# A change to a kernel

A Trainium2 kernel in Tile. Each change is traced through the code before it is run; then its result is given, and at the end why.

## The inputs

From the reference program:

~~~python
kernel_name = 'mk_sandwich_d2_jaxref_r8_bb7b89'
~~~

The reference program's inputs, by name, type and shape:

~~~text
L0_attn_hidden_states: float32 [4, 512, 256]
L0_attn_in_proj_w: float32 [4640, 256]
L0_attn_z_bias: float32 [256]
L0_attn_conv_w: float32 [4352, 4]
L0_attn_conv_b: float32 [4352]
L0_attn_D: float32 [32]
L0_attn_out_proj_w: float32 [256, 256]
L0_attn_norm1_w: float32 [256]
L0_attn_norm2_w: float32 [256]
L0_attn_gate_w: float32 [1024, 256]
L0_attn_up_w: float32 [1024, 256]
L0_attn_down_w: float32 [256, 1024]
L0_ffn_w_router: float32 [256, 8]
L0_ffn_w_fc: float32 [8, 256, 256]
L0_ffn_w_proj: float32 [8, 256, 256]
L1_attn_in_proj_w: float32 [512, 256]
L1_attn_gate_proj_w: float32 [512, 256]
L1_attn_out_proj_w: float32 [256, 512]
L1_attn_conv_weight: float32 [512, 4]
L1_attn_conv_bias: float32 [512]
L1_attn_dt_w: float32 [8, 64]
L1_attn_dt_b: float32 [8]
L1_attn_A_log: float32 [8, 64]
L1_attn_B: float32 [8, 64]
L1_attn_C: float32 [8, 64]
L1_attn_D: float32 [8, 64]
L1_ffn_gate: float32 [8, 256]
L1_ffn_expert_bias: float32 [8]
L1_ffn_w1: float32 [8, 128, 256]
L1_ffn_w2: float32 [8, 256, 128]
L1_ffn_w3: float32 [8, 128, 256]
L1_ffn_shared_w1: float32 [128, 256]
L1_ffn_shared_w2: float32 [256, 128]
L1_ffn_shared_w3: float32 [128, 256]
~~~

## The kernel

This version passes the check below. Parts that the changes do not touch are left out, as marked.

~~~python
from contextlib import ExitStack
import concourse.bass as bass
import concourse.tile as tile
from concourse import mybir
from concourse.masks import make_identity
from concourse._compat import with_exitstack
F32 = mybir.dt.float32
BF16 = mybir.dt.bfloat16
AF = mybir.ActivationFunctionType
ALU = mybir.AluOpType
AX = mybir.AxisListType
PSUM = bass.MemoryType.PSUM
B, L, DM = 4, 512, 256
P = 128
NC = L // P
NH = 32
NG = 8
EPS = 1e-5
NEG = -1e30
COLS = [
    ("norm1", 2), ("norm2", 2), ("zb", 2), ("cw", 34 * 4), ("cb", 34), ("D0", 2),
    ("cw1", 16), ("cb1", 4), ("alog", 4), ("B1", 4), ("C1", 4), ("D1", 4),
]
OFF, _o = {}, 0
for _n, _w in COLS:
    OFF[_n] = _o
    _o += _w
NCOL = _o
@with_exitstack
def tile_layers(
# ... lines 31 to 39 left out
    w_router: bass.AP,
    w_fc: bass.AP,
    w_proj: bass.AP,
    w1_in: bass.AP,
    w1_gate: bass.AP,
# ... lines 45 to 56 left out
):
    nc = tc.nc
    V, S, G, T = nc.vector, nc.scalar, nc.gpsimd, nc.tensor
    base = ctx.enter_context(tc.tile_pool(name="base", bufs=1))
    small = ctx.enter_context(tc.tile_pool(name="small", bufs=2))
    banks = [None]
    held = {"pj": 3, "cb": 2, "df": 2, "y": 1}
    def ps(tag, n=1):
        bufs = 1 if n > 1 or tag in ("yA", "yB") else min(held[tag], 2 if banks[0].name == "psum0" else 9)
        return banks[0].tile([P, n * 512], F32, tag=tag, name=f"ps_{tag}", bufs=bufs)
    xs = []
    for b in range(B):
        xt = base.tile([P, NC, DM], F32, tag=f"x{b}", name=f"x{b}")
        xs.append(xt)
    nc.sync.dma_start(out=xs[0], in_=x_in[0].rearrange("(c p) d -> p c d", p=P))
    col = base.tile([P, NCOL], F32, tag="col", name="col")
    nc.sync.dma_start(out=col, in_=cols)
    def cv(name, i=0):
        return col[:, OFF[name] + i : OFF[name] + i + 1]
    ident = base.tile([P, P], F32, tag="ident", name="ident")
    make_identity(nc, ident)
    nhalf = base.tile([P, NC], F32, tag="nhalf", name="nhalf")
    G.memset(nhalf, -0.5)
    rev = base.tile([P, 8], F32, tag="rev", name="rev")
    for i in range(8):
        G.memset(rev[:, i : i + 1], float(8 - i))
    def stats(src):
        st = small.tile([P, NC, 6], F32, tag="st", name="st")
        mv = small.tile([P, NC, 2], F32, tag="mv", name="mv")
        for c in range(NC):
            V.bn_stats(st[:, c, :], src[:, c, :])
            V.bn_aggr(mv[:, c, :], st[:, c, :])
        return mv
    def rsqrt(src, tag):
        ve = small.tile([P, NC], F32, tag=tag + "e", name=tag + "e")
        V.tensor_scalar_add(ve, src, EPS)
        r = small.tile([P, NC], F32, tag=tag, name=tag)
        G.tensor_tensor(r, ve, nhalf, ALU.pow)
        return r
    def norm_to(dst, src, mv, r, c):
        V.tensor_scalar(dst, src, mv[:, c, 0:1], r[:, c : c + 1], ALU.subtract, ALU.mult)
    def transposed(dst, tiles, scale=None):
        for k in range(2):
            p = ps("pj")
            for c in range(NC):
                T.transpose(p[:, c * P : (c + 1) * P], tiles[c][:, k * P : (k + 1) * P], ident)
            if scale is None:
                S.copy(dst[:, k, :], p)
            else:
                S.activation(dst[:, k, :], p, AF.Copy, scale=scale(k))
    def layernorm_T(pool, b):
        mv = stats(xs[b])
        r = rsqrt(mv[:, :, 1], "rs")
        xn = pool.tile([P, NC, DM], F32, tag="n4", name="xn", bufs=3)
        for c in range(NC):
            norm_to(xn[:, c, :], xs[b][:, c, :], mv, r, c)
        xT = pool.tile([P, 2, L], F32, tag="xT", name="xT", bufs=2)
        transposed(xT, [xn[:, c, :] for c in range(NC)])
        return xT
    def add_layernorm(pool, b, r_sb):
        mv = stats(r_sb)
        r = rsqrt(mv[:, :, 1], "rs")
        for c in range(NC):
            o = pool.tile([P, DM], F32, tag="lno", name="lno", bufs=2)
            norm_to(o, r_sb[:, c, :], mv, r, c)
            V.tensor_tensor(xs[b][:, c, :], xs[b][:, c, :], o, ALU.add)
    def conv(dst, p, w, bias):
        S.activation(dst, p, AF.Identity, bias=bias, scale=w(3))
        for s in (1, 2, 3):
            V.scalar_tensor_tensor(dst[:, s:], p[:, : L - s], w(3 - s), dst[:, s:], ALU.mult, ALU.add)
    def log1p_exp(pool, z_ps, shape, tag, bias=None):
        e = pool.tile(shape, F32, tag=tag + "e", name=tag + "e", bufs=1)
        if bias is None:
            S.activation(e, z_ps, AF.Abs)
        else:
            S.activation(e, z_ps, AF.Abs, bias=bias)
        S.activation(e, e, AF.Exp, scale=-1.0)
        u = pool.tile(shape, F32, tag=tag + "u", name=tag + "u", bufs=1)
        V.tensor_scalar_add(u, e, 1.0)
        d = pool.tile(shape, F32, tag=tag + "d", name=tag + "d", bufs=1)
        V.scalar_tensor_tensor(d, u, -1.0, e, ALU.add, ALU.subtract)
        S.activation(u, u, AF.Ln)
        V.tensor_tensor(u, u, d, ALU.subtract)
        return u
    def top1(l, pool, tag):
        shape = [P, NC, 8]
        m = pool.tile([P, NC], F32, tag=tag + "m", name=tag + "m")
        V.tensor_reduce(m, l, AX.X, ALU.max)
        r = pool.tile(shape, F32, tag=tag + "r", name=tag + "r")
        V.tensor_tensor(r, l, m.unsqueeze(2).to_broadcast(shape), ALU.is_equal)
        V.tensor_tensor(r, r, rev.unsqueeze(1).to_broadcast(shape), ALU.mult)
        q = pool.tile([P, NC], F32, tag=tag + "q", name=tag + "q")
        V.tensor_reduce(q, r, AX.X, ALU.max)
        V.tensor_tensor(r, r, q.unsqueeze(2).to_broadcast(shape), ALU.is_equal)
        return m, r
    def top2(l, pool):
        m1, o1 = top1(l, pool, "ta")
        l2 = pool.tile([P, NC, 8], F32, tag="tl", name="tl")
        V.scalar_tensor_tensor(l2, o1, -3e38, l, ALU.mult, ALU.add)
        m2, o2 = top1(l2, pool, "tb")
        return m1, o1, m2, o2
    def router(xT, w):
        p = ps("pj")
        lg = p[:, : NC * 8].rearrange("p (c e) -> p c e", e=8)
        for c in range(NC):
            for k in range(2):
                T.matmul(lg[:, c, :], xT[:, k, c * P : (c + 1) * P], w[:, k, :], start=(k == 0), stop=(k == 1))
        return lg
    def weights_T(wt, pool):
        p = ps("pj")
        for c in range(NC):
            T.transpose(p[:8, c * P : (c + 1) * P], wt[:, c, :], ident)
        wT = pool.tile([8, L], F32, tag="wT", name="wT", bufs=2)
        S.copy(wT, p[:8, :])
        return wT
    def rows(pt):
        return pt.rearrange("p (c d) -> p c d", d=DM)
    h1s = [base.tile([P, NC, DM], F32, tag=f"h{b}", name=f"h{b}") for b in range(B)]
    ffw = base.tile([P, 2, 1024], F32, tag="ffg", name="ffg")
    ffu = base.tile([P, 2, 1024], F32, tag="ffu", name="ffu")
    ffd = base.tile([P, 8, DM], F32, tag="ffd", name="ffd")
    with ExitStack() as c1:
        w0 = c1.enter_context(tc.tile_pool(name="w0", bufs=1))
        wk = c1.enter_context(tc.tile_pool(name="wk0", bufs=1))
        banks[0] = c1.enter_context(tc.tile_pool(name="psum0", bufs=1, space=PSUM))
        win = w0.tile([P, 2, 4640], F32, tag="win", name="win")
        def load_win(a, z):
            nc.sync.dma_start(out=win[:, :, a:z], in_=w_in[:, :, a:z])
        load_win(0, 512)
        load_win(4608, 4640)
        for b in range(1, B):
            nc.scalar.dma_start(out=xs[b], in_=x_in[b].rearrange("(c p) d -> p c d", p=P))
        for g in range(NG):
            load_win(512 + g * 256, 768 + g * 256)
            load_win(2560 + g * 256, 2816 + g * 256)
        wo = w0.tile([P, 2, DM], F32, tag="wo", name="wo")
        nc.sync.dma_start(out=wo, in_=w_out)
        nc.sync.dma_start(out=ffw, in_=w_gate)
        nc.sync.dma_start(out=ffu, in_=w_up)
        nc.sync.dma_start(out=ffd, in_=w_down)
        tri_u = w0.tile([P, P], F32, tag="tri_u", name="tri_u")
        G.memset(tri_u, 1.0)
        G.affine_select(out=tri_u, in_=tri_u, compare_op=ALU.is_ge, fill=0.0, base=0,
                        pattern=[[1, P]], channel_multiplier=-1)
        tri_s = w0.tile([P, P], F32, tag="tri_s", name="tri_s")
        G.memset(tri_s, 1.0)
        G.affine_select(out=tri_s, in_=tri_s, compare_op=ALU.is_gt, fill=0.0, base=0,
                        pattern=[[-1, P]], channel_multiplier=1)
        ones = w0.tile([P, P], F32, tag="ones", name="ones")
        G.memset(ones, 1.0)
        maskb = w0.tile([P, P], BF16, tag="maskb", name="maskb")
        G.memset(maskb, 0.0)
        G.affine_select(out=maskb, in_=maskb, compare_op=ALU.is_ge, fill=NEG, base=0,
                        pattern=[[1, P]], channel_multiplier=-1)
        identb = w0.tile([P, P], BF16, tag="identb", name="identb")
        V.tensor_copy(identb, ident)
        bdm = w0.tile([P, 4, 8], F32, tag="bdm", name="bdm")
# ... lines 214 to 217 left out
        St = w0.tile([P, 16, P], F32, tag="St", name="St")
        G.memset(St, 1.0)
        G.affine_select(out=St[0:64], in_=St[0:64], compare_op=ALU.is_equal, fill=0.0, base=0,
                        pattern=[[-1, 16], [0, P]], channel_multiplier=1)
        G.affine_select(out=St[64:128], in_=St[64:128], compare_op=ALU.is_equal, fill=0.0, base=-16,
                        pattern=[[-1, 16], [0, P]], channel_multiplier=1)
        alP = w0.tile([P, NC, 100], F32, tag="alP", name="alP")
# ... lines 225 to 228 left out
        selE = w0.tile([32, 2, P], F32, tag="selE", name="selE")
# ... lines 230 to 233 left out
        xz = w0.tile([P, 2, NC, 4, 4, 32], F32, tag="xz", name="xz")
        G.memset(xz, 0.0)
        Hz = []
        for m in range(4):
            z = w0.tile([P, 3, 4, 32], F32, tag=f"Hz{m}", name=f"Hz{m}")
            G.memset(z, 0.0)
            Hz.append(z)
        eA = w0.tile([P, 2, 4, 4, 8, 3], F32, tag="eA", name="eA")
        G.memset(eA, 0.0)
        for b in range(B):
# ... lines 244 to 247 left out
            q = small.tile([P, NC], F32, tag="q", name="q")
# ... lines 249 to 253 left out
            for c in range(NC):
                norm_to(h0[:, c, :], x[:, c, :], mv, r, c)
                u = wk.tile([P, DM], F32, tag="u", name="u", bufs=4)
                norm_to(u, x[:, c, :], mv, r2, c)
                us.append(u)
            uT = wk.tile([P, 2, L], F32, tag="uT", name="uT", bufs=2)
            transposed(uT, us, lambda k: cv("norm1", k))
            def proj(col0, n=P):
                p = ps("pj")
                for k in range(2):
                    T.matmul(p[:n, :], win[:, k, col0 : col0 + n], uT[:, k, :], start=(k == 0), stop=(k == 1))
                return p
            p = ps("pj")
# ... lines 267 to 272 left out
            al = wk.tile([P, NC, NH], F32, tag="al", name="al", bufs=1)
# ... lines 274 to 280 left out
            p = ps("pj")
            for i, m in enumerate((tri_u, tri_s, ones)):
                T.matmul(p[:, i * P : (i + 1) * P], m, alf, start=True, stop=True)
            ee = wk.tile([P, 3, NC, NH], F32, tag="ee", name="ee", bufs=1)
            S.activation(ee.rearrange("p a c h -> p (a c h)"), p[:, : 3 * P], AF.Exp)
            p = ps("pj")
            for c in range(NC):
                T.matmul(p[:100, c * P : (c + 1) * P], alP[:, c, :], tri_u, start=True, stop=True)
            Mv = wk.tile([P, L], F32, tag="Mv", name="Mv", bufs=2)
# ... lines 290 to 299 left out
            ebT = wk.tile([P, 2, L], F32, tag="ebT", name="ebT", bufs=1)
            for k in range(2):
                p = ps("pj")
                T.matmul(p, selE[:, k, :], Mv[0:32, :], start=True, stop=True)
                S.activation(ebT[:, k, :], p, AF.Exp)
            zT = wk.tile([P, 2, L], F32, tag="zT", name="zT")
# ... lines 306 to 308 left out
            xcT = wk.tile([P, 2, L], F32, tag="xcT", name="xcT")
            xd = wk.tile([P, 2, 3, 16, 8], F32, tag="xd", name="xd")
# ... lines 311 to 313 left out
                p = ps("pj")
# ... lines 315 to 322 left out
            def load_pair(pr):
                BT = wk.tile([P, L], F32, tag="BT", name="BT", bufs=4)
                m = 2 + pr
                conv(BT, proj(512 + pr * P), lambda t: cv("cw", m * 4 + t), cv("cb", m))
                CT = wk.tile([P, L], F32, tag="CT", name="CT", bufs=4)
                m2 = 18 + pr
                conv(CT, proj(2560 + pr * P), lambda t: cv("cw", m2 * 4 + t), cv("cb", m2))
                p = ps("pj")
                for c in range(3):
                    T.transpose(p[:, c * P : (c + 1) * P], BT[:, c * P : (c + 1) * P], ident)
                bt = wk.tile([P, 3, P], F32, tag="bt", name="bt", bufs=3)
                S.copy(bt.rearrange("p c d -> p (c d)"), p[:, : 3 * P])
                return BT, CT, bt
            def scores(pair, BT, CT):
                df, cb = ps("df", 2), ps("cb", 2)
# ... lines 338 to 348 left out
                sc = wk.tile([P, 2 * L], F32, tag="sc", name="sc", bufs=3)
# ... lines 350 to 352 left out
            def states(k, m, pairs):
                p = ps("pj")
# ... lines 355 to 360 left out
                H = wk.tile([P, 4, 8, 3], F32, tag="H", name="H", bufs=2)
# ... lines 362 to 365 left out
            gT = wk.tile([P, 2, L], F32, tag="gT", name="gT")
            order = [(k, m) for k in range(2) for m in range(4)]
            nxt = [load_pair(0), load_pair(1)]
            for g, (k, m) in enumerate(order):
                cur = nxt
                if m == 0:
                    yA, yB = ps("yA"), ps("yB")
                scs = [scores(k * 8 + i * 4 + m, cur[i][0], cur[i][1]) for i in range(2)]
                states(k, m, cur)
                if g + 1 < NG:
                    nxt = [load_pair(2 * g + 2), load_pair(2 * g + 3)]
                for c in range(NC):
                    for q in range(4):
                        T.matmul(yA[q * 32 : (q + 1) * 32, c * P : (c + 1) * P], xz[:, k, c, q, m, :],
                                 scs[q // 2][:, (q % 2) * L + c * P : (q % 2) * L + (c + 1) * P],
                                 start=(m == 0 and c == 0), stop=(m == 3 and c == 3), skip_group_check=True)
                for c in range(1, NC):
                    for q in range(4):
                        T.matmul(yB[q * 32 : (q + 1) * 32, c * P : (c + 1) * P], Hz[m][:, c - 1, q, :],
                                 cur[q // 2][1][:, c * P : (c + 1) * P],
                                 start=(m == 0 and c == 1), stop=(m == 3 and c == 3), skip_group_check=True)
                if m == 3:
                    V.scalar_tensor_tensor(gT[:, k, :], xcT[:, k, :], cv("D0", k), yA, ALU.mult, ALU.add)
                    V.tensor_tensor(ebT[:, k, P:], ebT[:, k, P:], yB[:, P:], ALU.mult)
                    G.tensor_tensor(gT[:, k, P:], gT[:, k, P:], ebT[:, k, P:], ALU.add)
                    G.tensor_tensor(gT[:, k, :], gT[:, k, :], zT[:, k, :], ALU.mult)
            for c2 in range(2):
                p = ps("pj")
                for i in range(2):
                    c = c2 * 2 + i
                    for k in range(2):
                        T.matmul(p[:, i * DM : (i + 1) * DM], gT[:, k, c * P : (c + 1) * P], wo[:, k, :],
                                 start=(k == 0), stop=(k == 1))
                V.tensor_tensor(h0[:, c2 * 2 : c2 * 2 + 2, :], h0[:, c2 * 2 : c2 * 2 + 2, :], rows(p), ALU.add)
    def store(b):
        nc.sync.dma_start(out=out[b].rearrange("(c p) d -> p c d", p=P), in_=xs[b])
    w2 = ctx.enter_context(tc.tile_pool(name="w2", bufs=1))
    wk = ctx.enter_context(tc.tile_pool(name="wk2", bufs=1))
    banks[0] = ctx.enter_context(tc.tile_pool(name="psum", bufs=1, space=PSUM))
    def weight(src, tag, dt=F32):
        t = w2.tile(list(src.shape), dt, tag=tag, name=tag)
        (nc.sync if dt == F32 else nc.gpsimd).dma_start(out=t, in_=src)
        return t
    sel8 = w2.tile([8, 8, P], F32, tag="sel8", name="sel8")
    G.memset(sel8, 1.0)
    G.affine_select(out=sel8, in_=sel8, compare_op=ALU.is_equal, fill=0.0, base=0,
                    pattern=[[-1, 8], [0, P]], channel_multiplier=1)
    wr = weight(w_router, "wr")
    fc = weight(w_fc, "fc")
    pj = weight(w_proj, "pjw")
    w1i = weight(w1_in, "w1i")
    w1g = weight(w1_gate, "w1g")
    w1o = weight(w1_out, "w1o")
    dtw = weight(dt_w, "dtw")
    dtb = weight(dt_b, "dtb")
    fg = weight(f_gate, "fg")
    fb = weight(f_bias, "fb")
    fw1 = weight(f_w1, "fw1", BF16)
    fw3 = weight(f_w3, "fw3", BF16)
    fw2 = weight(f_w2, "fw2", BF16)
    sw1 = weight(s_w1, "sw1")
    sw3 = weight(s_w3, "sw3")
    sw2 = weight(s_w2, "sw2")
    for b in range(B):
        h1 = h1s[b]
        mv = stats(h1)
        q = small.tile([P, NC], F32, tag="q", name="q")
        V.tensor_tensor(q, mv[:, :, 0], mv[:, :, 0], ALU.mult)
        V.tensor_tensor(q, q, mv[:, :, 1], ALU.add)
        r = rsqrt(q, "rs")
        v = wk.tile([P, NC, DM], F32, tag="n4", name="v", bufs=3)
        for c in range(NC):
            V.tensor_scalar_mul(v[:, c, :], h1[:, c, :], r[:, c : c + 1])
        vT = wk.tile([P, 2, L], F32, tag="xT", name="vT", bufs=2)
        transposed(vT, [v[:, c, :] for c in range(NC)], lambda k: cv("norm2", k))
        hT = [wk.tile([P, 4, L], F32, tag="q8", name=f"hT{i}", bufs=3) for i in range(2)]
        for f in range(8):
            gp, up = ps("cb"), ps("df")
            for p, w in ((gp, ffw), (up, ffu)):
                for k in range(2):
                    T.matmul(p, w[:, k, f * P : (f + 1) * P], vT[:, k, :], start=(k == 0), stop=(k == 1))
            sg = wk.tile([P, L], F32, tag="s2", name="sg", bufs=3)
            S.activation(sg, gp, AF.Silu)
            V.tensor_tensor(hT[f // 4][:, f % 4, :], sg, up, ALU.mult)
        for c2 in range(2):
            p = ps("pj")
            for i in range(2):
                c = c2 * 2 + i
                for f in range(8):
                    T.matmul(p[:, i * DM : (i + 1) * DM], hT[f // 4][:, f % 4, c * P : (c + 1) * P], ffd[:, f, :],
                             start=(f == 0), stop=(f == 7))
            V.tensor_tensor(h1[:, c2 * 2 : c2 * 2 + 2, :], h1[:, c2 * 2 : c2 * 2 + 2, :], rows(p), ALU.add)
        add_layernorm(wk, b, h1)
    def route0(b):
        xT = layernorm_T(wk, b)
        lg = small.tile([P, NC, 8], F32, tag="lg", name="lg")
        V.tensor_copy(lg, router(xT, wr))
        m1, o1, m2, o2 = top2(lg, small)
        V.tensor_tensor(m2, m2, m1, ALU.subtract)
        e = small.tile([P, NC], F32, tag="e", name="e")
        S.activation(e, m2, AF.Exp)
        p1 = small.tile([P, NC], F32, tag="p1", name="p1")
        V.tensor_scalar_add(p1, e, 1.0)
        V.reciprocal(p1, p1)
        V.tensor_tensor(e, e, p1, ALU.mult)
        shape = [P, NC, 8]
        V.tensor_tensor(o1, o1, p1.unsqueeze(2).to_broadcast(shape), ALU.mult)
        V.tensor_tensor(o2, o2, e.unsqueeze(2).to_broadcast(shape), ALU.mult)
        V.tensor_tensor(o1, o1, o2, ALU.add)
        return xT, weights_T(o1, wk)
    nxt = route0(0)
    for b in range(B):
        xT, wT = nxt
        if b + 1 < B:
            nxt = route0(b + 1)
        acc = [ps("cb"), ps("cb"), ps("df"), ps("df")]
        pend = []
        def flush(n):
            while len(pend) > n:
                i, h = pend.pop(0)
                for c in range(NC):
                    T.matmul(acc[c][:, :DM], h[:, c * P : (c + 1) * P], pj[:, i // 2, i % 2, :],
                             start=(i == 0), stop=(i == 15))
        for e in range(8):
            wb = ps("y")
            T.matmul(wb, sel8[:, e, :], wT, start=True, stop=True)
            wbs = wk.tile([P, L], F32, tag="a2", name="wbs", bufs=2)
            S.copy(wbs, wb)
            for d in range(2):
                p = ps("pj")
                for k in range(2):
                    T.matmul(p, fc[:, e, k, d * P : (d + 1) * P], xT[:, k, :], start=(k == 0), stop=(k == 1))
                rl = wk.tile([P, L], F32, tag="s2", name="rl", bufs=3)
                S.activation(rl, p, AF.Relu)
                h = wk.tile([P, L], F32, tag="h", name="h", bufs=4)
                V.tensor_tensor(h, rl, wbs, ALU.mult)
                V.tensor_tensor(h, h, rl, ALU.mult)
                pend.append((e * 2 + d, h))
                flush(1)
        flush(0)
        rsb = wk.tile([P, NC, DM], F32, tag="n4", name="rsb", bufs=3)
        for c in range(NC):
            S.copy(rsb[:, c, :], acc[c][:, :DM])
        add_layernorm(wk, b, rsb)
    sel2 = w2.tile([8, 4, 2, 64], F32, tag="sel2", name="sel2")
    G.memset(sel2, 1.0)
    G.affine_select(out=sel2, in_=sel2, compare_op=ALU.is_equal, fill=0.0, base=0,
                    pattern=[[-2, 4], [-1, 2], [0, 64]], channel_multiplier=1)
    An = w2.tile([P, 4], F32, tag="An", name="An")
    S.activation(An, col[:, OFF["alog"] : OFF["alog"] + 4], AF.Exp)
    V.tensor_scalar_mul(An, An, -1.0)
    for b in range(B):
        xT = layernorm_T(wk, b)
        X = wk.tile([P, 4, L], F32, tag="q8", name="X", bufs=3)
        Gt = wk.tile([P, 4, L], F32, tag="q8", name="Gt", bufs=3)
        for m in range(4):
            p = ps("pj")
            for k in range(2):
                T.matmul(p, w1i[:, k, m * P : (m + 1) * P], xT[:, k, :], start=(k == 0), stop=(k == 1))
            cx = wk.tile([P, L], F32, tag="s2", name="cx", bufs=3)
            conv(cx, p, lambda t, m=m: cv("cw1", m * 4 + t), cv("cb1", m))
            S.activation(X[:, m, :], cx, AF.Silu)
        dp = ps("y")
        for m in range(4):
            T.matmul(dp[:8, :], dtw[:, m, :], X[:, m, :], start=(m == 0), stop=(m == 3))
        dts = wk.tile([8, L], F32, tag="dts", name="dts", bufs=1)
        l1p = log1p_exp(wk, dp[:8, :], [8, L], "sq", bias=dtb)
        V.tensor_scalar(dts, dp[:8, :], dtb, 0.0, ALU.add, ALU.max)
        V.tensor_tensor(dts, dts, l1p, ALU.add)
        for m in range(4):
            p = ps("pj")
            for k in range(2):
                T.matmul(p, w1g[:, k, m * P : (m + 1) * P], xT[:, k, :], start=(k == 0), stop=(k == 1))
            S.activation(Gt[:, m, :], p, AF.Sigmoid)
        cm = wk.tile([P, 4, L], F32, tag="q8", name="cm", bufs=3)
        for m in range(4):
            db = ps("cb")
            T.matmul(db, sel2[:, m, :, :].rearrange("p a c -> p (a c)"), dts, start=True, stop=True)
            a = wk.tile([P, L], F32, tag="a2", name="a", bufs=2)
            S.activation(a, db, AF.Exp, scale=An[:, m : m + 1])
            u = wk.tile([P, L], F32, tag="h", name="uu", bufs=4)
            V.scalar_tensor_tensor(u, db, cv("B1", m), X[:, m, :], ALU.mult, ALU.mult)
            s = wk.tile([P, L], F32, tag="h", name="ss", bufs=4)
            V.tensor_tensor_scan(s, a, u, 0.0, ALU.mult, ALU.add)
            t = wk.tile([P, L], F32, tag="h", name="t", bufs=4)
            S.activation(t, X[:, m, :], AF.Copy, scale=cv("D1", m))
            V.scalar_tensor_tensor(t, s, cv("C1", m), t, ALU.mult, ALU.add)
            G.tensor_tensor(cm[:, m, :], t, Gt[:, m, :], ALU.mult)
        rsb = wk.tile([P, NC, DM], F32, tag="n4", name="rsb", bufs=3)
        for c2 in range(2):
            p = ps("df")
            for i in range(2):
                c = c2 * 2 + i
                for m in range(4):
                    T.matmul(p[:, i * DM : (i + 1) * DM], cm[:, m, c * P : (c + 1) * P], w1o[:, m, :],
                             start=(m == 0), stop=(m == 3))
            S.copy(rsb[:, c2 * 2 : c2 * 2 + 2, :], rows(p))
        add_layernorm(wk, b, rsb)
    def route1(b):
        xT = layernorm_T(wk, b)
        sc = small.tile([P, NC, 8], F32, tag="lg", name="sg")
        S.activation(sc, router(xT, fg), AF.Sigmoid)
        sel = small.tile([P, NC, 8], F32, tag="sel", name="sel")
        V.tensor_tensor(sel, sc, fb.unsqueeze(1).to_broadcast([P, NC, 8]), ALU.add)
        _, o1, _, o2 = top2(sel, small)
        V.tensor_tensor(o1, o1, o2, ALU.add)
        V.tensor_tensor(o1, o1, sc, ALU.mult)
        return xT, weights_T(o1, wk)
    nxt = route1(0)
    for b in range(B):
        xT, wT = nxt
        if b + 1 < B:
            nxt = route1(b + 1)
        def gated(dst, w1, w3, rhs):
            gp, up = ps("cb"), ps("df")
            for p, w in ((gp, w1), (up, w3)):
                for k in range(2):
                    T.matmul(p, w[:, k, :], rhs[:, k, :], start=(k == 0), stop=(k == 1))
            sg = wk.tile([P, L], F32, tag="s2", name="sg", bufs=3)
            S.activation(sg, gp, AF.Silu)
            V.tensor_tensor(dst, sg, up, ALU.mult)
        hs = wk.tile([P, L], F32, tag="hs", name="hs")
        gated(hs, sw1, sw3, xT)
        he = wk.tile([P, 8, L], BF16, tag="q8", name="he", bufs=3)
        for e in range(8):
            wb = ps("y")
            T.matmul(wb, sel8[:, e, :], wT, start=True, stop=True)
            xb = wk.tile([P, 2, L], BF16, tag="xb", name="xb", bufs=2)
            V.tensor_tensor(xb, xT, wb.unsqueeze(1).to_broadcast([P, 2, L]), ALU.mult)
            gated(he[:, e, :], fw1[:, e, :, :], fw3[:, e, :, :], xb)
        rsb = wk.tile([P, NC, DM], F32, tag="n4", name="rsb", bufs=3)
        for c2 in range(2):
            p = ps("pj")
            for i in range(2):
                c = c2 * 2 + i
                o = p[:, i * DM : (i + 1) * DM]
                T.matmul(o, hs[:, c * P : (c + 1) * P], sw2, start=True, stop=False)
                for e in range(8):
                    T.matmul(o, he[:, e, c * P : (c + 1) * P], fw2[:, e, :], start=False, stop=(e == 7))
            S.copy(rsb[:, c2 * 2 : c2 * 2 + 2, :], rows(p))
        add_layernorm(wk, b, rsb)
        store(b)
def _arranged(i):
    import numpy as np
    def f(n):
        return np.asarray(i[n])
    def kt(w, k):
        return np.ascontiguousarray(w.reshape(k, P, -1).transpose(1, 0, 2))
    def cols(v):
        return v.reshape(-1, P).T
    a, z = "L0_attn_", "L1_attn_"
    o = np.arange(2048).reshape(2, 2, 2, 4, 64).transpose(0, 3, 1, 2, 4).reshape(-1)
# ... lines 618 to 637 left out
    dtw = f(z + "dt_w")
# ... lines 639 to 669 left out
def kernel(**inputs):
# ... lines 671 to 677 left out
    for name, a in _arranged(inputs).items():
        a = _np.ascontiguousarray(a)
        arrays[f"in_{name}_dram"] = a
        args.append(nc.dram_tensor(f"in_{name}_dram", a.shape, _mybir.dt.from_np(a.dtype), kind="ExternalInput").ap())
    o = nc.dram_tensor("out_0_dram", (B, L, DM), _mybir.dt.float32, kind="ExternalOutput").ap()
# ... lines 683 to 687 left out
~~~

## The check

Each version is built for the chip and then run in the instruction-level simulator with its race detector on. The run must end, and the outputs must be finite and agree with the reference within bounds. A version can fail by a data race, a semaphore race, a deadlock, NaN or inf, wrong values, a read of memory that it has not written, or a refusal by the build. The simulator fills memory that was never written with NaN and refuses most reads of bytes that still belong to an earlier tile. Tile gives a tile its slot at its first write; tiles of one tag take their slots in the order in which the code first writes them, while other ready work may be reordered; a deadlock over slots is found when the kernel is built.

## Change 1, to the kernel above

~~~diff
--- before.py
+++ after.py
@@ -60,9 +60,9 @@
     base = ctx.enter_context(tc.tile_pool(name="base", bufs=1))
     small = ctx.enter_context(tc.tile_pool(name="small", bufs=2))
     banks = [None]
-    held = {"pj": 3, "cb": 2, "df": 2, "y": 1}
+    held = {"pj": 2, "df": 1, "cb": 1, "yA": 1, "yB": 1, "acc": 2, "a": 3, "b": 3}
     def ps(tag, n=1):
-        bufs = 1 if n > 1 or tag in ("yA", "yB") else min(held[tag], 2 if banks[0].name == "psum0" else 9)
+        bufs = held[tag]
         return banks[0].tile([P, n * 512], F32, tag=tag, name=f"ps_{tag}", bufs=bufs)
     xs = []
     for b in range(B):
@@ -80,9 +80,9 @@
     rev = base.tile([P, 8], F32, tag="rev", name="rev")
     for i in range(8):
         G.memset(rev[:, i : i + 1], float(8 - i))
-    def stats(src):
-        st = small.tile([P, NC, 6], F32, tag="st", name="st")
-        mv = small.tile([P, NC, 2], F32, tag="mv", name="mv")
+    def stats(src, s=""):
+        st = small.tile([P, NC, 6], F32, tag="st" + s, name="st")
+        mv = small.tile([P, NC, 2], F32, tag="mv" + s, name="mv")
         for c in range(NC):
             V.bn_stats(st[:, c, :], src[:, c, :])
             V.bn_aggr(mv[:, c, :], st[:, c, :])
@@ -95,31 +95,28 @@
         return r
     def norm_to(dst, src, mv, r, c):
         V.tensor_scalar(dst, src, mv[:, c, 0:1], r[:, c : c + 1], ALU.subtract, ALU.mult)
-    def transposed(dst, tiles, scale=None):
+    def transposed(dst, tiles, scale=None, bank="pj"):
         for k in range(2):
-            p = ps("pj")
+            p = ps(bank)
             for c in range(NC):
                 T.transpose(p[:, c * P : (c + 1) * P], tiles[c][:, k * P : (k + 1) * P], ident)
             if scale is None:
                 S.copy(dst[:, k, :], p)
             else:
                 S.activation(dst[:, k, :], p, AF.Copy, scale=scale(k))
-    def layernorm_T(pool, b):
-        mv = stats(xs[b])
-        r = rsqrt(mv[:, :, 1], "rs")
-        xn = pool.tile([P, NC, DM], F32, tag="n4", name="xn", bufs=3)
+    def layernorm_T(xT, b, s):
+        mv = stats(xs[b], s)
+        r = rsqrt(mv[:, :, 1], "rs" + s)
+        xn = h1s[b]
         for c in range(NC):
             norm_to(xn[:, c, :], xs[b][:, c, :], mv, r, c)
-        xT = pool.tile([P, 2, L], F32, tag="xT", name="xT", bufs=2)
-        transposed(xT, [xn[:, c, :] for c in range(NC)])
-        return xT
-    def add_layernorm(pool, b, r_sb):
-        mv = stats(r_sb)
-        r = rsqrt(mv[:, :, 1], "rs")
+        transposed(xT, [xn[:, c, :] for c in range(NC)], None, s)
+    def add_layernorm(b, r_sb, s):
+        mv = stats(r_sb, s)
+        r = rsqrt(mv[:, :, 1], "rs" + s)
         for c in range(NC):
-            o = pool.tile([P, DM], F32, tag="lno", name="lno", bufs=2)
-            norm_to(o, r_sb[:, c, :], mv, r, c)
-            V.tensor_tensor(xs[b][:, c, :], xs[b][:, c, :], o, ALU.add)
+            norm_to(r_sb[:, c, :], r_sb[:, c, :], mv, r, c)
+            V.tensor_tensor(xs[b][:, c, :], xs[b][:, c, :], r_sb[:, c, :], ALU.add)
     def conv(dst, p, w, bias):
         S.activation(dst, p, AF.Identity, bias=bias, scale=w(3))
         for s in (1, 2, 3):
@@ -133,10 +130,9 @@
         S.activation(e, e, AF.Exp, scale=-1.0)
         u = pool.tile(shape, F32, tag=tag + "u", name=tag + "u", bufs=1)
         V.tensor_scalar_add(u, e, 1.0)
-        d = pool.tile(shape, F32, tag=tag + "d", name=tag + "d", bufs=1)
-        V.scalar_tensor_tensor(d, u, -1.0, e, ALU.add, ALU.subtract)
+        V.scalar_tensor_tensor(e, u, -1.0, e, ALU.add, ALU.subtract)
         S.activation(u, u, AF.Ln)
-        V.tensor_tensor(u, u, d, ALU.subtract)
+        V.tensor_tensor(u, u, e, ALU.subtract)
         return u
     def top1(l, pool, tag):
         shape = [P, NC, 8]
@@ -155,18 +151,18 @@
         V.scalar_tensor_tensor(l2, o1, -3e38, l, ALU.mult, ALU.add)
         m2, o2 = top1(l2, pool, "tb")
         return m1, o1, m2, o2
-    def router(xT, w):
-        p = ps("pj")
+    def router(xT, w, bank):
+        p = ps(bank)
         lg = p[:, : NC * 8].rearrange("p (c e) -> p c e", e=8)
         for c in range(NC):
             for k in range(2):
                 T.matmul(lg[:, c, :], xT[:, k, c * P : (c + 1) * P], w[:, k, :], start=(k == 0), stop=(k == 1))
         return lg
-    def weights_T(wt, pool):
-        p = ps("pj")
+    def weights_T(wt, bank):
+        p = ps(bank)
         for c in range(NC):
             T.transpose(p[:8, c * P : (c + 1) * P], wt[:, c, :], ident)
-        wT = pool.tile([8, L], F32, tag="wT", name="wT", bufs=2)
+        wT = wk.tile([8, L], F32, tag="wT" if bank == "a" else "sqe", name="wT", bufs=2 if bank == "a" else 1)
         S.copy(wT, p[:8, :])
         return wT
     def rows(pt):
@@ -397,8 +393,6 @@
                         T.matmul(p[:, i * DM : (i + 1) * DM], gT[:, k, c * P : (c + 1) * P], wo[:, k, :],
                                  start=(k == 0), stop=(k == 1))
                 V.tensor_tensor(h0[:, c2 * 2 : c2 * 2 + 2, :], h0[:, c2 * 2 : c2 * 2 + 2, :], rows(p), ALU.add)
-    def store(b):
-        nc.sync.dma_start(out=out[b].rearrange("(c p) d -> p c d", p=P), in_=xs[b])
     w2 = ctx.enter_context(tc.tile_pool(name="w2", bufs=1))
     wk = ctx.enter_context(tc.tile_pool(name="wk2", bufs=1))
     banks[0] = ctx.enter_context(tc.tile_pool(name="psum", bufs=1, space=PSUM))
@@ -410,9 +404,14 @@
     G.memset(sel8, 1.0)
     G.affine_select(out=sel8, in_=sel8, compare_op=ALU.is_equal, fill=0.0, base=0,
                     pattern=[[-1, 8], [0, P]], channel_multiplier=1)
+    sel2 = w2.tile([8, 4, 2, 64], F32, tag="sel2", name="sel2")
+    G.memset(sel2, 1.0)
+    G.affine_select(out=sel2, in_=sel2, compare_op=ALU.is_equal, fill=0.0, base=0,
+                    pattern=[[-2, 4], [-1, 2], [0, 64]], channel_multiplier=1)
+    An = w2.tile([P, 4], F32, tag="An", name="An")
+    S.activation(An, col[:, OFF["alog"] : OFF["alog"] + 4], AF.Exp)
+    V.tensor_scalar_mul(An, An, -1.0)
     wr = weight(w_router, "wr")
-    fc = weight(w_fc, "fc")
-    pj = weight(w_proj, "pjw")
     w1i = weight(w1_in, "w1i")
     w1g = weight(w1_gate, "w1g")
     w1o = weight(w1_out, "w1o")
@@ -426,40 +425,48 @@
     sw1 = weight(s_w1, "sw1")
     sw3 = weight(s_w3, "sw3")
     sw2 = weight(s_w2, "sw2")
-    for b in range(B):
+    def feed_forward(b):
         h1 = h1s[b]
-        mv = stats(h1)
+        mv = stats(h1, "a")
         q = small.tile([P, NC], F32, tag="q", name="q")
         V.tensor_tensor(q, mv[:, :, 0], mv[:, :, 0], ALU.mult)
         V.tensor_tensor(q, q, mv[:, :, 1], ALU.add)
-        r = rsqrt(q, "rs")
-        v = wk.tile([P, NC, DM], F32, tag="n4", name="v", bufs=3)
+        r = rsqrt(q, "rsa")
+        v = wk.tile([P, NC, DM], F32, tag="v", name="v", bufs=1)
         for c in range(NC):
             V.tensor_scalar_mul(v[:, c, :], h1[:, c, :], r[:, c : c + 1])
-        vT = wk.tile([P, 2, L], F32, tag="xT", name="vT", bufs=2)
-        transposed(vT, [v[:, c, :] for c in range(NC)], lambda k: cv("norm2", k))
-        hT = [wk.tile([P, 4, L], F32, tag="q8", name=f"hT{i}", bufs=3) for i in range(2)]
+        vT = wk.tile([P, 2, L], F32, tag="xTa", name="vT", bufs=3)
+        transposed(vT, [v[:, c, :] for c in range(NC)], lambda k: cv("norm2", k), "a")
+        yield 1.0
+        hT = []
         for f in range(8):
-            gp, up = ps("cb"), ps("df")
+            if f % 2 == 0:
+                hT.append(wk.tile([P, 2, L], F32, tag="hT", name="hT", bufs=4))
+            gp, up = ps("a"), ps("a")
             for p, w in ((gp, ffw), (up, ffu)):
                 for k in range(2):
                     T.matmul(p, w[:, k, f * P : (f + 1) * P], vT[:, k, :], start=(k == 0), stop=(k == 1))
-            sg = wk.tile([P, L], F32, tag="s2", name="sg", bufs=3)
+            sg = wk.tile([P, L], F32, tag="s2a", name="sg", bufs=3)
             S.activation(sg, gp, AF.Silu)
-            V.tensor_tensor(hT[f // 4][:, f % 4, :], sg, up, ALU.mult)
+            V.tensor_tensor(hT[f // 2][:, f % 2, :], sg, up, ALU.mult)
+            yield 3.4
         for c2 in range(2):
-            p = ps("pj")
+            p = ps("a")
             for i in range(2):
                 c = c2 * 2 + i
                 for f in range(8):
-                    T.matmul(p[:, i * DM : (i + 1) * DM], hT[f // 4][:, f % 4, c * P : (c + 1) * P], ffd[:, f, :],
+                    T.matmul(p[:, i * DM : (i + 1) * DM], hT[f // 2][:, f % 2, c * P : (c + 1) * P], ffd[:, f, :],
                              start=(f == 0), stop=(f == 7))
+                yield 3.4
             V.tensor_tensor(h1[:, c2 * 2 : c2 * 2 + 2, :], h1[:, c2 * 2 : c2 * 2 + 2, :], rows(p), ALU.add)
-        add_layernorm(wk, b, h1)
-    def route0(b):
-        xT = layernorm_T(wk, b)
+        add_layernorm(b, h1, "a")
+        yield 1.0
+    def route0(b, got):
+        xT = wk.tile([P, 2, L], F32, tag="xTa", name="xT0", bufs=3)
+        layernorm_T(xT, b, "a")
+        yield 1.0
         lg = small.tile([P, NC, 8], F32, tag="lg", name="lg")
-        V.tensor_copy(lg, router(xT, wr))
+        V.tensor_copy(lg, router(xT, wr, "a"))
         m1, o1, m2, o2 = top2(lg, small)
         V.tensor_tensor(m2, m2, m1, ALU.subtract)
         e = small.tile([P, NC], F32, tag="e", name="e")
@@ -472,130 +479,135 @@
         V.tensor_tensor(o1, o1, p1.unsqueeze(2).to_broadcast(shape), ALU.mult)
         V.tensor_tensor(o2, o2, e.unsqueeze(2).to_broadcast(shape), ALU.mult)
         V.tensor_tensor(o1, o1, o2, ALU.add)
-        return xT, weights_T(o1, wk)
-    nxt = route0(0)
-    for b in range(B):
-        xT, wT = nxt
-        if b + 1 < B:
-            nxt = route0(b + 1)
-        acc = [ps("cb"), ps("cb"), ps("df"), ps("df")]
+        yield 1.0
+        got.append((xT, weights_T(o1, "a")))
+        yield 1.0
+    def experts0(b, got):
+        xT, wT = got[0]
+        acc = [ps("acc"), ps("acc")]
         pend = []
         def flush(n):
             while len(pend) > n:
-                i, h = pend.pop(0)
+                i, h, wp = pend.pop(0)
                 for c in range(NC):
-                    T.matmul(acc[c][:, :DM], h[:, c * P : (c + 1) * P], pj[:, i // 2, i % 2, :],
-                             start=(i == 0), stop=(i == 15))
+                    T.matmul(acc[c // 2][:, (c % 2) * DM : (c % 2 + 1) * DM], h[:, c * P : (c + 1) * P],
+                             wp[:, 2 + i % 2, :], start=(i == 0 and c % 2 == 0), stop=(i == 15 and c % 2 == 1),
+                             skip_group_check=True)
         for e in range(8):
-            wb = ps("y")
+            we = wk.tile([P, 4, DM], F32, tag="we", name="we", bufs=3)
+            nc.sync.dma_start(out=we[:, 0:2, :], in_=w_fc[:, e])
+            nc.sync.dma_start(out=we[:, 2:4, :], in_=w_proj[:, e])
+            wb = ps("a")
             T.matmul(wb, sel8[:, e, :], wT, start=True, stop=True)
-            wbs = wk.tile([P, L], F32, tag="a2", name="wbs", bufs=2)
+            wbs = wk.tile([P, L], F32, tag="wbs", name="wbs", bufs=2)
             S.copy(wbs, wb)
             for d in range(2):
-                p = ps("pj")
+                p = ps("a")
                 for k in range(2):
-                    T.matmul(p, fc[:, e, k, d * P : (d + 1) * P], xT[:, k, :], start=(k == 0), stop=(k == 1))
-                rl = wk.tile([P, L], F32, tag="s2", name="rl", bufs=3)
+                    T.matmul(p, we[:, k, d * P : (d + 1) * P], xT[:, k, :], start=(k == 0), stop=(k == 1))
+                rl = wk.tile([P, L], F32, tag="s2a", name="rl", bufs=3)
                 S.activation(rl, p, AF.Relu)
-                h = wk.tile([P, L], F32, tag="h", name="h", bufs=4)
+                h = wk.tile([P, L], F32, tag="ha", name="h", bufs=3)
                 V.tensor_tensor(h, rl, wbs, ALU.mult)
                 V.tensor_tensor(h, h, rl, ALU.mult)
-                pend.append((e * 2 + d, h))
+                pend.append((e * 2 + d, h, we))
                 flush(1)
+                yield 3.8
         flush(0)
-        rsb = wk.tile([P, NC, DM], F32, tag="n4", name="rsb", bufs=3)
-        for c in range(NC):
-            S.copy(rsb[:, c, :], acc[c][:, :DM])
-        add_layernorm(wk, b, rsb)
-    sel2 = w2.tile([8, 4, 2, 64], F32, tag="sel2", name="sel2")
-    G.memset(sel2, 1.0)
-    G.affine_select(out=sel2, in_=sel2, compare_op=ALU.is_equal, fill=0.0, base=0,
-                    pattern=[[-2, 4], [-1, 2], [0, 64]], channel_multiplier=1)
-    An = w2.tile([P, 4], F32, tag="An", name="An")
-    S.activation(An, col[:, OFF["alog"] : OFF["alog"] + 4], AF.Exp)
-    V.tensor_scalar_mul(An, An, -1.0)
-    for b in range(B):
-        xT = layernorm_T(wk, b)
-        X = wk.tile([P, 4, L], F32, tag="q8", name="X", bufs=3)
-        Gt = wk.tile([P, 4, L], F32, tag="q8", name="Gt", bufs=3)
+        rsb = h1s[b]
+        for c2 in range(2):
+            S.copy(rsb[:, c2 * 2 : c2 * 2 + 2, :], rows(acc[c2]))
+        add_layernorm(b, rsb, "a")
+        yield 1.0
+    def mixer1(b):
+        xT = wk.tile([P, 2, L], F32, tag="xTb", name="xT1", bufs=2)
+        layernorm_T(xT, b, "b")
+        yield 1.0
+        X = wk.tile([P, 4, L], F32, tag="q8", name="X", bufs=2)
         for m in range(4):
-            p = ps("pj")
+            p = ps("b")
             for k in range(2):
                 T.matmul(p, w1i[:, k, m * P : (m + 1) * P], xT[:, k, :], start=(k == 0), stop=(k == 1))
-            cx = wk.tile([P, L], F32, tag="s2", name="cx", bufs=3)
+            cx = wk.tile([P, L], F32, tag="s2b", name="cx", bufs=2)
             conv(cx, p, lambda t, m=m: cv("cw1", m * 4 + t), cv("cb1", m))
             S.activation(X[:, m, :], cx, AF.Silu)
-        dp = ps("y")
+            yield 1.7
+        dp = ps("b")
         for m in range(4):
             T.matmul(dp[:8, :], dtw[:, m, :], X[:, m, :], start=(m == 0), stop=(m == 3))
-        dts = wk.tile([8, L], F32, tag="dts", name="dts", bufs=1)
-        l1p = log1p_exp(wk, dp[:8, :], [8, L], "sq", bias=dtb)
-        V.tensor_scalar(dts, dp[:8, :], dtb, 0.0, ALU.add, ALU.max)
-        V.tensor_tensor(dts, dts, l1p, ALU.add)
+        yield 3.4
+        Gt = wk.tile([P, 4, L], F32, tag="q8", name="Gt", bufs=2)
         for m in range(4):
-            p = ps("pj")
+            p = ps("b")
             for k in range(2):
                 T.matmul(p, w1g[:, k, m * P : (m + 1) * P], xT[:, k, :], start=(k == 0), stop=(k == 1))
             S.activation(Gt[:, m, :], p, AF.Sigmoid)
-        cm = wk.tile([P, 4, L], F32, tag="q8", name="cm", bufs=3)
+            yield 1.7
+        dts = log1p_exp(wk, dp[:8, :], [8, L], "sq", bias=dtb)
+        rel = wk.tile([8, L], F32, tag="sqe", name="rel", bufs=1)
+        V.tensor_scalar(rel, dp[:8, :], dtb, 0.0, ALU.add, ALU.max)
+        V.tensor_tensor(dts, dts, rel, ALU.add)
         for m in range(4):
-            db = ps("cb")
+            db = ps("b")
             T.matmul(db, sel2[:, m, :, :].rearrange("p a c -> p (a c)"), dts, start=True, stop=True)
-            a = wk.tile([P, L], F32, tag="a2", name="a", bufs=2)
+            a = wk.tile([P, L], F32, tag="ab", name="a", bufs=2)
             S.activation(a, db, AF.Exp, scale=An[:, m : m + 1])
-            u = wk.tile([P, L], F32, tag="h", name="uu", bufs=4)
+            u = wk.tile([P, L], F32, tag="hb", name="uu", bufs=4)
             V.scalar_tensor_tensor(u, db, cv("B1", m), X[:, m, :], ALU.mult, ALU.mult)
-            s = wk.tile([P, L], F32, tag="h", name="ss", bufs=4)
+            s = wk.tile([P, L], F32, tag="hb", name="ss", bufs=4)
             V.tensor_tensor_scan(s, a, u, 0.0, ALU.mult, ALU.add)
-            t = wk.tile([P, L], F32, tag="h", name="t", bufs=4)
+            t = wk.tile([P, L], F32, tag="hb", name="t", bufs=4)
             S.activation(t, X[:, m, :], AF.Copy, scale=cv("D1", m))
             V.scalar_tensor_tensor(t, s, cv("C1", m), t, ALU.mult, ALU.add)
-            G.tensor_tensor(cm[:, m, :], t, Gt[:, m, :], ALU.mult)
-        rsb = wk.tile([P, NC, DM], F32, tag="n4", name="rsb", bufs=3)
+            G.tensor_tensor(Gt[:, m, :], t, Gt[:, m, :], ALU.mult)
+            yield 0.9
+        rsb = h1s[b]
         for c2 in range(2):
-            p = ps("df")
+            p = ps("b")
             for i in range(2):
                 c = c2 * 2 + i
                 for m in range(4):
-                    T.matmul(p[:, i * DM : (i + 1) * DM], cm[:, m, c * P : (c + 1) * P], w1o[:, m, :],
+                    T.matmul(p[:, i * DM : (i + 1) * DM], Gt[:, m, c * P : (c + 1) * P], w1o[:, m, :],
                              start=(m == 0), stop=(m == 3))
             S.copy(rsb[:, c2 * 2 : c2 * 2 + 2, :], rows(p))
-        add_layernorm(wk, b, rsb)
-    def route1(b):
-        xT = layernorm_T(wk, b)
-        sc = small.tile([P, NC, 8], F32, tag="lg", name="sg")
-        S.activation(sc, router(xT, fg), AF.Sigmoid)
+            yield 3.4
+        add_layernorm(b, rsb, "b")
+        yield 1.0
+    def experts1(b):
+        xT = wk.tile([P, 2, L], F32, tag="xTb", name="xT2", bufs=2)
+        layernorm_T(xT, b, "b")
+        yield 1.0
+        sc = small.tile([P, NC, 8], F32, tag="lg1", name="sg")
+        S.activation(sc, router(xT, fg, "b"), AF.Sigmoid)
         sel = small.tile([P, NC, 8], F32, tag="sel", name="sel")
         V.tensor_tensor(sel, sc, fb.unsqueeze(1).to_broadcast([P, NC, 8]), ALU.add)
         _, o1, _, o2 = top2(sel, small)
         V.tensor_tensor(o1, o1, o2, ALU.add)
         V.tensor_tensor(o1, o1, sc, ALU.mult)
-        return xT, weights_T(o1, wk)
-    nxt = route1(0)
-    for b in range(B):
-        xT, wT = nxt
-        if b + 1 < B:
-            nxt = route1(b + 1)
+        yield 1.0
         def gated(dst, w1, w3, rhs):
-            gp, up = ps("cb"), ps("df")
+            gp, up = ps("b"), ps("b")
             for p, w in ((gp, w1), (up, w3)):
                 for k in range(2):
                     T.matmul(p, w[:, k, :], rhs[:, k, :], start=(k == 0), stop=(k == 1))
-            sg = wk.tile([P, L], F32, tag="s2", name="sg", bufs=3)
+            sg = wk.tile([P, L], F32, tag="s2b", name="sg", bufs=2)
             S.activation(sg, gp, AF.Silu)
             V.tensor_tensor(dst, sg, up, ALU.mult)
-        hs = wk.tile([P, L], F32, tag="hs", name="hs")
+        hs = wk.tile([P, L], F32, tag="hb", name="hs", bufs=4)
         gated(hs, sw1, sw3, xT)
-        he = wk.tile([P, 8, L], BF16, tag="q8", name="he", bufs=3)
+        yield 3.4
+        wT = weights_T(o1, "b")
+        he = wk.tile([P, 8, L], BF16, tag="q8", name="he", bufs=2)
         for e in range(8):
-            wb = ps("y")
+            wb = ps("b")
             T.matmul(wb, sel8[:, e, :], wT, start=True, stop=True)
             xb = wk.tile([P, 2, L], BF16, tag="xb", name="xb", bufs=2)
             V.tensor_tensor(xb, xT, wb.unsqueeze(1).to_broadcast([P, 2, L]), ALU.mult)
             gated(he[:, e, :], fw1[:, e, :, :], fw3[:, e, :, :], xb)
-        rsb = wk.tile([P, NC, DM], F32, tag="n4", name="rsb", bufs=3)
+            yield 1.8
+        rsb = h1s[b]
         for c2 in range(2):
-            p = ps("pj")
+            p = ps("b")
             for i in range(2):
                 c = c2 * 2 + i
                 o = p[:, i * DM : (i + 1) * DM]
@@ -603,8 +615,45 @@
                 for e in range(8):
                     T.matmul(o, he[:, e, c * P : (c + 1) * P], fw2[:, e, :], start=False, stop=(e == 7))
             S.copy(rsb[:, c2 * 2 : c2 * 2 + 2, :], rows(p))
-        add_layernorm(wk, b, rsb)
-        store(b)
+            yield 2.6
+        add_layernorm(b, rsb, "b")
+        nc.sync.dma_start(out=out[b].rearrange("(c p) d -> p c d", p=P), in_=xs[b])
+        yield 0.0
+    def together(*lanes):
+        live = [[0.0, n, total, iter(gens)] for n, (total, gens) in enumerate(lanes)]
+        def one_by_one(gens):
+            for g in gens:
+                yield from g()
+        for l in live:
+            l[3] = one_by_one(l[3])
+        while live:
+            live.sort(key=lambda l: (l[0], l[1]))
+            l = live[0]
+            step = next(l[3], None)
+            if step is None:
+                live.pop(0)
+            else:
+                l[0] += step / l[2]
+    got = [[] for _ in range(B)]
+    FF, R0, E0, M1, E1 = 46.0, 3.0, 62.0, 25.0, 28.0
+    def ff(b):
+        return lambda: feed_forward(b)
+    def r0(b):
+        return lambda: route0(b, got[b])
+    def e0(b):
+        return lambda: experts0(b, got[b])
+    def m1(b):
+        return lambda: mixer1(b)
+    def e1(b):
+        return lambda: experts1(b)
+    together((FF, [ff(0)]))
+    together((FF, [ff(1)]), (FF / 4, [r0(0)]))
+    together((E0 + FF, [e0(0), ff(2)]), (E0 / 2, [r0(1)]))
+    together((E0 + FF, [e0(1), ff(3)]), (E0 / 2, [r0(2)]), (M1 + E1, [m1(0), e1(0)]))
+    together((E0, [e0(2)]), (E0 / 4, [r0(3)]), (M1, [m1(1)]))
+    together((E0, [e0(3)]), (M1 + E1, [e1(1), m1(2)]))
+    together((M1, [m1(3)]), (E1, [e1(2)]))
+    together((E1, [e1(3)]))
 def _arranged(i):
     import numpy as np
     def f(n):
~~~

### Trace

1. The hunks in order.
- `held` and `ps`: every tag gets a fixed count; later tags are "acc" 2, "a" 3, "b" 3.
- `stats` gains suffix `s`, giving new `small` tags.
- `transposed`, `layernorm_T`: bank argument; `add_layernorm`: suffix `s`; `h1s[b]` is scratch; normalising is in place.
- `log1p_exp`: `d` goes, its result lands in `e`, tag "sqe".
- `router`, `weights_T`: bank argument; for bank "b", `wT` uses tag "sqe", bufs=1.
- `store` removed; `sel2` and `An` hoisted; resident `fc` and `pj` removed.
- `feed_forward`, `route0`, `experts0`, `mixer1`, `experts1` become generators. `we` streams weights; `acc` packs four chunks into two banks. "q8" has two slots for `X`, `Gt`, `he`. `Gt` takes over from `cm`.
- `together` interleaves lanes by accumulated fractions; eight calls follow.

2. PSUM space. In psum0: pj 2, df 2 banks × 1, cb 2 banks × 1, yA 1, yB 1, which is 8. In the later pool: 2 + 3 + 3 = 8. The Trainium skill's PSUM page gives 8 banks of 2 KiB. In psum0 the counts equal the old ones: `min(3, 2)` for pj, 1 for the wide tags. Closed.

3. SBUF space in bytes per partition.
- base: x 16384, h 16384, three ff tiles 24576, col 214 × 4 = 856, ident 512, nhalf and rev 48: 58760.
- w2: sel8 4096, sel2 2048, w1i/w1g/w1o 12288, fw1/fw3/fw2 12288, sw1/sw3/sw2 3072, small ones about 308: 34100.
- wk2 in KiB: v 4, xTa 12, hT 16, s2a 6, wT 4, sqe 2, squ 2, we 12, wbs 4, ha 6, xTb 8, q8 16, s2b 4, ab 4, hb 8, xb 4: 112, or 114688.
- The sum is 207548. `small`, with two slots per tag, is about 3.3 KB even when each tag is rounded to 32 bytes: near 210.8 KB, against about 208 KiB (SBUF page). It fits narrowly.

4. Does packing `acc` lose a partial sum? The start flag is `i == 0 and c % 2 == 0`. For c=0 it clears the bank's bits and writes columns 0–255. Then c=1, without start, finds clear bits in columns 256–511 and overwrites. For i=1..15 all add. The PSUM page states that clearing covers the bank and that clear bits mean overwrite; matmuls complete in program order. Closed.

5. Streamed weights: `we[:, 0:2, :]` receives `w_fc[:, e]` ([P, 2, 256]) and `we[:, 2:4, :]` receives `w_proj[:, e]`. `pend` carries `we`, and `flush(1)` holds at most one older entry, so two `we` tiles are live against three slots. `wp[:, 2 + i % 2, :]` matches the old `pj[:, i // 2, i % 2, :]`. Closed.

6. Scratch in `h1s[b]`: `feed_forward(b)` finishes in its call before `route0(b)` starts in the next. Each later stage on the same b follows in a later call or in the same lane. In-place `V.scalar_tensor_tensor(e, u, -1.0, e, ...)` has equal input and output patterns, and `u` takes Ln afterwards. In the "sq" chain, `rel` is first written after the last read of `e`. Values look sound.

7. Lanes on bank "a": the hT tag has four slots for the four tiles of one b. The xTa tag has three slots; one worker and one router need no more. A feed-forward step needs `gp` and `up`; router tiles are consumed by their own copies. No standing holder appears there.

8. Lanes on "b" need care: `mixer1` holds `dp` over four gate steps. Alone, that is `dp` plus one `p` at a time in three slots. The calls with `[m1(0), e1(0)]` and `[e1(1), m1(2)]` put both in one lane, hence in sequence. Only `together((M1, [m1(3)]), (E1, [e1(2)]))` interleaves a mixer with experts1.

9. Question: can wT and `e`, both on the single "sqe" slot, block each other in that call? Times are computed from the yields.
- Mixer, divided by 25: layernorm 0; X steps .04, .108, .176, .244; `dp` .312; Gt m=0..3 at .448, .516, .584, .652; `log1p_exp` with db m=0 at .72.
- Experts, divided by 28: layernorm 0; router .036; `hs` .071; `weights_T` with e=0 at .193; e=1..7 at .257, .321, .386, .450, .514, .579, .643; output steps .707 and .8.
In written order the last `T.matmul(wb, sel8[:, e, :], wT, ...)` at .643 precedes `log1p_exp` at .72. The "sqe" order alone forms no cycle.

10. Now "q8", bufs=2. First writes: `X` at .04, `he` at .193, `Gt` at .448. `Gt` is third and needs `X` or `he` released.
- `he` is released only after the output matmuls at .707 and .8.
- `X` is released only after `u` and `t` of m=3, behind `dts` and the db tiles at .72 and later.
So `S.activation(Gt[:, m, :], p, AF.Sigmoid)` cannot run until work written later has run.

11. The "b" slots while that activation waits:
- `dp` is written at .312 and keeps slot one. Its first reader is `S.activation(e, z_ps, AF.Abs, bias=bias)`, whose `e` needs "sqe", held by wT until expert 7's wb matmul.
- Gt m=0 at .448 writes `p`, slot two, whose only reader is the blocked Sigmoid.
- Experts e=4 (.450) and e=5 (.514) can go through slot three one tile at a time: `wb` into xb, `gp` into `sg`, then `up`.
- Gt m=1 at .516 writes `p` into slot three; its reader is blocked too.
- Expert e=6 at .579 wants `wb` on tag "b": no slot is left.

12. Is there an escape by reordering? Tiles of one tag are first written in code order, so e=6's `wb` cannot pass Gt m=1's `p`, nor `e` pass wT. The wait chain is: e=6 wb → a "b" slot → either Sigmoid on `Gt` (→ "q8" → `he` output matmuls or db work, both on later "b" tiles) or the `dp` reader (→ "sqe" → expert 7's wb, also a later "b" tile). Every way to free a slot passes through a "b" tile after e=6. Step 9's relief over "sqe" does not help, since expert 7 is never reached.

13. Are the slots freed by leftovers of the previous call? `m1(2)` and `e1(1)` leave tiles whose readers are all written before this call, so they drain, giving exactly two "q8" slots and three "b" slots. The left-out lines do not alter this.

14. Weighing: SBUF and PSUM fit, and packing and in-place values close. The cycle in the seventh `together` call follows from fixed slot counts and written order, so it holds on every schedule and should be met while slots are assigned at build. The forecast is a deadlock over "q8" and "b", tightened by "sqe".

Verdict before the run: it deadlocks (chance of passing: 4 in 100).

### Result

The version deadlocked.

~~~text
DeadlockException: Deadlock detected!
Tile sqe_8078 (needed by I-8079, InstActivation from kernel.py::129) is waiting for a slot of tag 'sqe' (without tag= or offset=, a tile's tag is its name) of pool 'wk2' (bufs=1); all of that tag's slots are held by wT_7920.
Tile Gt_7989 (needed by I-7993, InstActivation from kernel.py::544) is waiting for a slot of tag 'q8' of pool 'wk2' (bufs=2); all of that tag's slots are held by X_7877, he_7922.
Tile ps_b_8024 (needed by I-8025, InstMatmult from kernel.py::603) is waiting for a slot of tag 'b' of pool 'psum' (bufs=3); all of that tag's slots are held by ps_b_7958, ps_b_7990, ps_b_8020.
If the tiles on a line above must be live at the same time, raise bufs= for their tag or give some of them another tag.
  line 732, in kernel: with _tile.TileContext(nc) as tc:
~~~

## Trying a fix

Steps 10 to 12 found it: `Gt_7989` waits for `X_7877` or `he_7922`; `sqe_8078` (`e`) waits for `wT_7920`; `ps_b_8024`, expert 6's `wb`, waits for `ps_b_7958` (`dp`) and `ps_b_7990`, `ps_b_8020` (gate tiles). The mixer and the experts of this call must not overlap.

~~~diff
--- before.py
+++ after.py
@@ -653,5 +653,5 @@
     together((E0, [e0(2)]), (E0 / 4, [r0(3)]), (M1, [m1(1)]))
     together((E0, [e0(3)]), (M1 + E1, [e1(1), m1(2)]))
-    together((M1, [m1(3)]), (E1, [e1(2)]))
+    together((M1 + E1, [e1(2), m1(3)]))
     together((E1, [e1(3)]))
 def _arranged(i):
~~~

In one lane `he` has its output matmuls written before `Gt`, and expert 7 has read `wT` before `e`. The mixer alone then needs `dp` plus one tile at a time of the three "b" slots. Calls four and six already use such a lane, and no count or space total changes. The other calls keep their interleaving. What remains is a value or race fault that the build error hid; the trace found none. Chance of passing: 88 in 100.

The patched version passed the check.

The run confirms that running `e1(2)` and `m1(3)` in one lane removes the deadlock, and the values agree; the patched version was not run on a chip. The patch cures the fault with more order than needed: this call loses its interleaving. The cause says the two stages "must not overlap", which is too strong: a third "q8" slot would likely keep the overlap, but by step 3's sum its 8192 bytes need room freed elsewhere.

## Why change 1 failed

The rule that decides the case is the one given under the check: tiles of one tag are first written in code order, and a tile waits while its tag's slots are all held. A cycle of such waits is found at build. Before the change "q8" had three slots, `dp` used tag "y", and the mixer loop was written entirely before the `route1` experts loop.

On a chip. The build stops while the instructions are being ordered, so no program exists and nothing reaches a chip.

The trace in hindsight. The forecast of the deadlock was right. Steps 10 to 12 decided it, on the timeline of step 9, and they hold. The ids bear that timeline out: two experts of 13 ids each run from 7994 to 8019, between the gate tiles of m=0 and m=1. The recounted space sum of 207548 bytes before `small` and the lane times hold. The failing build did not test the value arguments of steps 4 to 6. The patched version keeps those lines and passes, so its run bears them out. The operand layout of step 5 rests partly on the left-out `_arranged`.

To carry over. When a change interleaves or reorders work that shares slot tags, or takes slots from a tag, lay out the written order (here, the yields in time) and, at each blocked first write, list who holds each slot. Then check that at least one holder can be released without the blocked tile or a tile of the same tag written later, whether it is needed directly or through waits on other tags.
